# A change to a kernel

A Trainium2 kernel in raw Bass. Each change is traced through the code before it is run; then its result is given, and at the end why.

## The inputs

From the reference program:

~~~python
kernel_name = 'mk_xattn_ffn_d4_seqx_r8_9ba4a2'
~~~

The reference program's inputs, by name, type and shape:

~~~text
x: float32 [4, 256, 128]
ctx_768: float32 [4, 1601, 96]
mask_BxS_bf1: bool [4, 256]
mask_BxS2_bf1: bool [4, 1601]
mask_BxS_bk0: bool [4, 256]
L0_xattn_Wq: float32 [128, 128]
L0_xattn_Wk: float32 [96, 128]
L0_xattn_Wv: float32 [96, 128]
L0_xattn_W_film_in: float32 [128, 256]
L0_xattn_b_film_in: float32 [256]
L0_xattn_W_film_out: float32 [128, 256]
L0_xattn_b_film_out: float32 [256]
L0_xattn_g_norm_in: float32 [128]
L0_xattn_b_norm_in: float32 [128]
L0_xattn_g_norm_out: float32 [128]
L0_xattn_b_norm_out: float32 [128]
L0_xattn_g_ffn: float32 [128]
L0_xattn_b_ffn: float32 [128]
L0_xattn_W1: float32 [128, 512]
L0_xattn_b1: float32 [512]
L0_xattn_W2: float32 [512, 128]
L0_xattn_b2: float32 [128]
L0_xattn_log_dt: float32 [128]
L0_xattn_A_re: float32 [128, 64]
L0_xattn_A_im: float32 [128, 64]
L0_xattn_C_re: float32 [128, 64]
L0_xattn_C_im: float32 [128, 64]
L0_xattn_D_skip: float32 [128]
L0_xattn_mod_gate: float32 []
L0_ffn_Wq: float32 [128, 128]
L0_ffn_bq: float32 [128]
L0_ffn_Wk: float32 [128, 128]
L0_ffn_bk: float32 [128]
L0_ffn_Wv: float32 [128, 128]
L0_ffn_bv: float32 [128]
L0_ffn_Wo: float32 [128, 128]
L0_ffn_bo: float32 [128]
L0_ffn_router_w: float32 [128, 1]
L0_ffn_router_b: float32 [1]
L0_ffn_W1: float32 [4, 128, 512]
L0_ffn_b1: float32 [4, 512]
L0_ffn_W2: float32 [4, 512, 128]
L0_ffn_b2: float32 [4, 128]
L0_ffn_ln1_g: float32 [128]
L0_ffn_ln1_b: float32 [128]
L0_ffn_ln2_g: float32 [128]
L0_ffn_ln2_b: float32 [128]
L1_xattn_prompt: float32 [1, 64, 128]
L1_xattn_w_prompt: float32 [128, 96]
L1_xattn_w_img: float32 [128, 96]
L1_xattn_w_q: float32 [128, 512]
L1_xattn_w_k: float32 [96, 512]
L1_xattn_w_v: float32 [96, 512]
L1_xattn_w_out: float32 [512, 128]
L1_xattn_b_out: float32 [128]
L1_ffn_shared_w1: float32 [512, 128]
L1_ffn_shared_b1: float32 [512]
L1_ffn_shared_w2: float32 [128, 512]
L1_ffn_shared_b2: float32 [128]
L1_ffn_router_w: float32 [8, 128]
L1_ffn_router_b: float32 [8]
L1_ffn_spec_w1: float32 [8, 512, 128]
L1_ffn_spec_b1: float32 [8, 512]
L1_ffn_spec_w2: float32 [8, 128, 512]
L1_ffn_spec_b2: float32 [8, 128]
L2_xattn_Wq: float32 [128, 128]
L2_xattn_Wkv: float32 [256, 96]
L2_ffn_gate_w: float32 [128, 8]
L2_ffn_gate_b: float32 [8]
L2_ffn_w1: float32 [8, 128, 128]
L2_ffn_b1: float32 [8, 128]
L2_ffn_w2: float32 [8, 128, 128]
L2_ffn_b2: float32 [8, 128]
L2_ffn_w3: float32 [8, 128, 128]
L2_ffn_b3: float32 [8, 128]
L3_xattn_Wq: float32 [128, 128]
L3_xattn_Wk: float32 [128, 96]
L3_xattn_Wv: float32 [128, 96]
L3_xattn_Wo: float32 [128, 128]
L3_ffn_Wg: float32 [128, 8]
L3_ffn_Ws1: float32 [128, 256]
L3_ffn_Ws3: float32 [128, 256]
L3_ffn_Ws2: float32 [256, 128]
L3_ffn_We1: float32 [8, 128, 256]
L3_ffn_We3: float32 [8, 128, 256]
L3_ffn_We2: float32 [8, 256, 128]
~~~

## The kernel

This version passes the check below. Parts that the changes do not touch are left out, as marked.

~~~python
from contextlib import ExitStack
import concourse.bass as bass
from concourse import mybir
F32 = mybir.dt.float32
BF16 = mybir.dt.bfloat16
I32 = mybir.dt.int32
U32 = mybir.dt.uint32
ALU = mybir.AluOpType
ACT = mybir.ActivationFunctionType
AX = mybir.AxisListType
P = 128
B, T, D = 4, 256, 128
NT = T // P
S2, DC = 1601, 96
CT = (S2 + P - 1) // P
LAST = S2 - (CT - 1) * P
CH = 401
S2P = 4 * CH
EPS = 1e-5
TOPK, H0, DH0 = 32, 4, 32
# ... lines 21 to 25 left out
MARK = -3.0e38
# ... lines 27 to 49 left out
def build_in(nc, dram, ctx):
    def sb(name, shape, dt=F32):
        return ctx.enter_context(nc.sbuf_tensor(name, shape, dt))
    signal = {}
    def s(name):
        if name not in signal:
            signal[name] = ctx.enter_context(nc.semaphore(name))
        return signal[name]
    def lasting(name):
        return ctx.enter_context(nc.semaphore(name))
    weights_in = lasting("weights_in")
    setup_dve = lasting("setup_dve")
    setup_stage = lasting("setup_stage")
    setup_act = lasting("setup_act")
    setup_pe = lasting("setup_pe")
    kernel_out = lasting("kernel_out")
    kernel_in = lasting("kernel_in")
    pass_done = lasting("pass_done")
# ... lines 68 to 73 stand in the diff
    books = {"a": ([], {}), "b": ([], {})}
    now = ["a"]
    def put(pe, name, reader):
        order, number = books[now[0]]
        n = len(order)
        if n >= RING:
            before, count = order[n - RING]
            pe.wait_ge(s("ring_read_" + before), count)
        order.append((reader, 1 + sum(r == reader for r, _ in order)))
        number[name] = n
        return ring[:, n % RING, :]
    def full(e, name):
        number = books[now[0]][1]
        e.wait_ge(s("ring_full"), number[name] + 1)
        return ring[:, number[name] % RING, :]
    def made(e, name):
        order, number = books[now[0]]
        reader, count = order[number[name]]
        e.wait_ge(s("ring_read_" + reader), count)
    def filled(e, name):
        e.wait_ge(s("ring_full"), books[now[0]][1][name] + 1)
    resident = ["ident", "iota8", "sel", "sel2", "cF", "cG", "cols", "row1", "l0x_Wq", "l0x_Wk", "l0x_Wv",
# ... lines 96 to 98 left out
                "l3x_Wk", "l3x_Wv", "l3x_Wo", "l3f_gate"]
    w = {n: sb("w_" + n, list(dram[n].shape)) for n in resident}
# ... lines 101 to 107 stand in the diff
        r = ROW1[name]
        pick = w["ident"][0:len(ROW1), r:r + 1].to_broadcast([len(ROW1), rows])
# ... lines 110 to 116 left out
    X = sb("X", [P, NT, D])
    XN = sb("XN", [P, NT, D])
    XG = sb("XG", [P, NT, D])
    XNT = sb("XNT", [P, T])
    ctxT = sb("ctxT", [DC, N1])
# ... lines 122 to 127 left out
    XS = sb("XS", [P, B, NT, D])
    arena = sb("arena", [P, 17124])
    def carve(at, shape, dt=F32, rows=P):
        n = 1
        for k in shape:
            n *= k
        words = n if dt == F32 else (n + 1) // 2
        assert at + words <= 17124, (at, words)
        v = arena[0:rows, at:at + words]
        if dt != F32:
            v = v.bitcast(dt)[:, 0:n]
        if len(shape) == 2:
            v = v.rearrange("p (a b) -> p a b", a=shape[0])
        if len(shape) == 3:
            v = v.rearrange("p (a b c) -> p a b c", a=shape[0], b=shape[1])
        return v, at + words
    block = ctx.enter_context(nc.Block())
    def norm_vector(dve, u, src, dst=None):
        dst = XN if dst is None else dst
        for t in range(NT):
            dve.bn_stats(bn6[:, t, :], src[:, t, :]).then_inc(s("norm_stats"), 1)
        dve.wait_ge(s("norm_stats"), NT * (u + 1))
        for t in range(NT):
            dve.bn_aggr(mv[:, t, :], bn6[:, t, :]).then_inc(s("norm_var"), 1)
        dve.wait_ge(s("norm_var"), NT * (u + 1))
        dve.wait_ge(s("norm_rstd"), u + 1)
        for t in range(NT):
            dve.tensor_scalar(dst[:, t, :], src[:, t, :], mv[:, t, 0:1], rstd[:, t:t + 1],
                              ALU.subtract, ALU.mult).then_inc(s("normed"), 1)
# ... lines 157 to 161 left out
    def turn_tensor(pe, name, src, reader):
        bank = put(pe, name, reader)
        for t in range(NT):
            mm = pe.transpose(bank[:, t * P:(t + 1) * P], src[:, t, :], w["ident"][:])
        mm.then_inc(s("ring_full"), 1)
# ... lines 167 to 169 left out
    def norm_scalar(act, u, dst, affine=None):
        bank = full(act, ("norm", u))
        scale, bias = (col(affine[0]), col(affine[1])) if affine else (1.0, 0.0)
        act.activation(dst, bank[:, 0:T], ACT.Identity, scale=scale, bias=bias).then_inc(s("ring_read_act"), 1)
    def affine_vector(dve, u, g, b, dst, plus=None):
        dve.wait_ge(s("normed"), NT * (u + 1))
        G = rowb[:, ROWB[g], :].unsqueeze(1).to_broadcast([P, NT, D])
        Bb = rowb[:, ROWB[b], :].unsqueeze(1).to_broadcast([P, NT, D])
        dve.tensor_tensor(XG[:], XN[:], G, ALU.mult).then_inc(s("affine"), 1)
        n = affine_count[0] = affine_count[0] + 1
        dve.wait_ge(s("affine"), n)
        dve.tensor_tensor(dst, XG[:], Bb, ALU.add).then_inc(s("affine"), 1)
        n = affine_count[0] = affine_count[0] + 1
        dve.wait_ge(s("affine"), n)
        if plus is not None:
            dve.tensor_tensor(X[:], dst, plus, ALU.add).then_inc(s("affine"), 1)
            n = affine_count[0] = affine_count[0] + 1
            dve.wait_ge(s("affine"), n)
    affine_count = [0]
    at = 0
    s4_angle, at = carve(at, [16, P])
    s4_round, at = carve(at, [16, P])
    s4_V, at = carve(at, [16, P])
    s4_U, at = carve(at, [16, P])
    s4_amp, at = carve(at, [16, P])
# ... lines 195 to 198 left out
    for _n in scans:
        s4[_n], at = carve(at, [P])
    s4_K, _ = carve(at, [16, P], rows=16)
    KL = XG
    k_dram = nc.dram_tensor("scan_kernel", (16, 16, P), F32, kind="Internal").ap()
    def setup_sync(sp):
        for n in resident:
            sp.dma_start(w[n][:], dram[n]).then_inc(weights_in, 16)
        sp.dma_start(rowb[:], dram["rowb"].unsqueeze(0).to_broadcast([P, len(ROWB), P])).then_inc(weights_in, 16)
# ... lines 208 to 213 stand in the diff
        sp.dma_start(KL[:], k_dram.rearrange("(c a) b d -> (a b) c d", c=NT)).then_inc(kernel_in, 16)
    def setup_vector(dve):
# ... lines 216 to 224 left out
        dve.wait_ge(weights_in, 16 * n_weights)
# ... lines 226 to 233 left out
        add = lambda o, a, b: link(dve.tensor_tensor(o, a, b, ALU.add))
# ... lines 235 to 245 left out
        dve.sem_inc(setup_stage, 1)
# ... lines 247 to 272 left out
        def angles(step, shift):
# ... lines 274 to 277 left out
            dve.sem_inc(setup_stage, 1)
# ... lines 279 to 291 left out
        dve.sem_inc(setup_stage, 1)
        dve.wait_ge(setup_act, 6 + 17 + 17 + 1 + 4 + 2)
    def setup_scalar(act):
# ... lines 295 to 300 left out
        act.wait_ge(weights_in, 16 * n_weights)
# ... lines 302 to 309 left out
        link(act.activation(s4_round, s4_angle, ACT.Sin, scale=TURN))
# ... lines 311 to 313 left out
        link(act.activation(s4_round, s4_angle, ACT.Sin, scale=TURN))
# ... lines 315 to 317 left out
        link(act.activation(s4_round, s4_angle, ACT.Sin, scale=TURN))
# ... lines 319 to 325 left out
        act.activation(KF[:], acc[:].rearrange("p (a b) -> p a b", a=4), ACT.Copy).then_inc(setup_act, 1)
        act.wait_ge(setup_act, 6 + 17 + 17 + 1 + 4 + 2)
    def setup_tensor(pe):
        pe.wait_ge(weights_in, 16 * n_weights)
# ... lines 330 to 342 left out
    at = 0
    KT, at = carve(at, [S2P])
# ... lines 345 to 351 stand in the diff
    at = H0 * T + 3 * S2P
    CC, at = carve(at, [T], rows=DC)
    C0, at = carve(at, [T])
    XF, at = carve(at, [NT, D])
    Y, at = carve(at, [4, D])
    prod, at = carve(at, [4, 2 * D])
    YT, at = carve(at, [T])
    assert at <= H0 * T + 5 * S2P
    XT = sb("XT", [P, NT, D])
# ... lines 361 to 401 stand in the diff
            if n:
                pe.wait_ge(s("top_marked"), n)
                pe.wait_ge(s("l0x_exp"), n)
            for c in range(4):
                k = slice(c * CH, (c + 1) * CH)
                pe.matmul(wide[:, c, 0:CH], ones_bf[:], vmask_bf[:, k], start=True, stop=False)
# ... lines 408 to 436 stand in the diff
        pe.matmul(bank[:, 0:T], w["l0x_Wv"][:], CC, start=True, stop=True).then_inc(s("ring_full"), 1)
        made(pe, "l0x_c")
        for i, name in enumerate(("l0x_W_film_in", "l0x_W_film_out")):
            bank = put(pe, ("film", i), "act")
            for j in range(2):
                mm = pe.matmul(bank[:, j * T:(j + 1) * T], w[name][:, j * P:(j + 1) * P], C0, start=True, stop=True)
            mm.then_inc(s("ring_full"), 1)
# ... lines 444 to 446 left out
        bank = put(pe, "dft", "dve")
# ... lines 448 to 451 left out
        mm.then_inc(s("ring_full"), 1)
        pe.wait_ge(s("spectrum"), 4)
        bank = put(pe, "idft", "dve")
        for m in range(4):
            mm = pe.matmul(bank[:, 0:T], Y[:, m, :], w["cG"][:, m, :], start=m == 0, stop=m == 3)
        mm.then_inc(s("ring_full"), 1)
# ... lines 458 to 464 left out
    def turn_back(pe, name, src, reader):
        bank = put(pe, name, reader)
        for t in range(NT):
            mm = pe.transpose(bank[:, t * P:(t + 1) * P], src[:, t * P:(t + 1) * P], w["ident"][:])
        mm.then_inc(s("ring_full"), 1)
    def up_tensor(pe, name, W1, k=4):
        for i in range(2):
# ... lines 472 to 475 left out
            mm.then_inc(s("ring_full"), 1)
    def up_scalar(act, name, dst, func, bias):
        for i in range(2):
# ... lines 479 to 482 left out
            ins.then_inc(s("ring_read_act"), 1)
    def down_tensor(pe, name, bias, W2, k=4, src=None):
        src = H if src is None else src
        bank = put(pe, name, "dve")
        for t in range(NT):
            o = bank[:, t * P:(t + 1) * P]
            if bias:
                add_row(pe, o, bias, P)
# ... lines 491 to 513 stand in the diff
            if n:
                act.wait_ge(s("top_sum"), n)
            if n >= 2:
                act.wait_ge(s("top_rec"), n - 1)
            act.activation(top_e[:], top[:, n % 2, :], ACT.Exp, bias=neg_max[:, n % 2:n % 2 + 1],
                           accum_out=zsum[:, n % 2:n % 2 + 1]).then_inc(s("top_sum"), 1)
        def mean(t):
            for g0 in range(0, CT, 4):
                bank = full(act, ("l0x_mean", t, g0))
                k, n = (4, P) if g0 + 4 <= CT else (CT - g0, LAST)
                act.activation(AT[0:n, g0:g0 + k, :], bank[0:n, 0:k * P].rearrange("p (k n) -> p k n", k=k),
# ... lines 525 to 533 stand in the diff
        bank = full(act, "l0x_c")
        act.activation(C0, bank[:, 0:T], ACT.Copy).then_inc(s("ring_read_act"), 1)
        for i in range(2):
            bank = full(act, ("film", i))
            for j in range(2):
                ins = act.activation(FS[:, 2 * i + j, :], bank[:, j * T:(j + 1) * T], ACT.Identity,
                                     scale=col("gate"), bias=film_bias[:, 2 * i + j:2 * i + j + 1])
            ins.then_inc(s("ring_read_act"), 1)
        bank = full(act, "xf")
        act.activation(XF.rearrange("p t d -> p (t d)"), bank[:, 0:T], ACT.Copy).then_inc(s("ring_read_act"), 1)
        norm_scalar(act, 2, XNT[:], ("g_ffn", "b_ffn"))
        up_scalar(act, "l0x_h", H, ACT.Gelu, ("l0x_b1", 0))
# ... lines 546 to 572 stand in the diff
            ins.then_inc(s("top_step"), 1)
# ... lines 574 to 588 stand in the diff
            step(dve.max(best[:, 0:8], scores0))
            dve.tensor_scalar(neg_max[:, i:i + 1], best[:, 0:1], -1.0, None, ALU.mult).then_inc(s("top_neg"), 1)
            dve.match_replace(marked, best[:, 0:8], scores0, MARK).then_inc(s("top_marked"), 1)
            dve.wait_ge(s("top_marked"), n + 1)
            for r in range(1, TOPK // 8):
                if r == 2 and n:
                    recip(n - 1)
                step(dve.max(best[:, 8 * r:8 * r + 8], marked))
                ins = dve.match_replace(marked, best[:, 8 * r:8 * r + 8], marked, MARK)
# ... lines 598 to 604 stand in the diff
        dve.tensor_tensor(XNT1[:], XNT1[:], FS[:, 1, :], ALU.add).then_inc(s("filmed"), 1)
        bank = full(dve, "dft")
# ... lines 607 to 620 left out
        bank = full(dve, "idft")
# ... lines 622 to 626 left out
        bank = full(dve, "y_tm")
        flat = lambda v: v[:].rearrange("p t d -> p (t d)")
        dve.tensor_tensor(flat(X1), flat(XT), bank[:, 0:T], ALU.add).then_inc(s("ring_read_dve"), 1)
        made(dve, "y_tm")
        norm_vector(dve, 2, X1)
        bank = full(dve, "l0x_y")
# ... lines 633 to 639 stand in the diff
    QB, at = carve(at, [H16, T], BF16)
    VA, at = carve(at, [2 * CT, 4, 32])
    PT, at = carve(at, [3, 2 * T])
    qf, at = carve(at, [4, T])
    qr, at = carve(at, [4, T])
    q1, at = carve(at, [4, T], BF16)
    q2, at = carve(at, [4, T], BF16)
    q3, at = carve(at, [4, T], BF16)
    qa, at = carve(at, [4, T], BF16)
    qb, at = carve(at, [4, T], BF16)
    KR, at = carve(at, [2, CH])
# ... lines 651 to 687 left out
    def heads16_tensor(pe, a, N):
# ... lines 689 to 704 left out
        for step in steps:
            kind, g = step[0], step[1]
            if kind == "q":
# ... lines 708 to 710 left out
                mm.then_inc(s("ring_full"), 1)
            elif kind == "k":
                at, n = chunks[step[2]]
                bank = put(pe, (name,) + step, "dve")
                pe.matmul(bank[:, 0:n], a["Wk"][:, g, :], src[0:rows, at:at + n], start=True, stop=True).then_inc(s("ring_full"), 1)
            elif kind == "v":
# ... lines 717 to 723 left out
                mm.then_inc(s("ring_full"), 1)
# ... lines 725 to 737 left out
            elif kind == "n":
# ... lines 739 to 743 left out
                mm.then_inc(s("ring_full"), 1)
            elif kind == "s":
# ... lines 746 to 757 left out
                mm.then_inc(s("ring_full"), 1)
# ... lines 759 to 765 left out
            elif kind == "o":
# ... lines 767 to 770 left out
                mm.then_inc(s("ring_full"), 1)
        N["use"] += 1
        N["kr"] += 4 * len(chunks)
    def heads16_scalar(act, a, N):
# ... lines 775 to 777 left out
        for step in steps:
# ... lines 779 to 784 left out
            elif kind == "v":
# ... lines 786 to 793 left out
                ins.then_inc(s("ring_read_act"), 1)
            elif kind == "n":
                bank = full(act, (name,) + step)
                act.activation(nmT[:, g % 2, :], bank[0:8, 0:T], ACT.Copy).then_inc(s("ring_read_act"), 1)
            elif kind == "s":
# ... lines 799 to 803 left out
                act.activation(PT[0:r, N["s"] % 3, :], bank[0:r, :], ACT.Exp).then_inc(s("ring_read_act"), 1)
# ... lines 805 to 829 left out
                    ins = dve.tensor_scalar(qf[:, 2 * g + i, :], bank[:, i * T:(i + 1) * T], bias, a["scale"],
                                            ALU.add, ALU.mult)
# ... lines 832 to 927 left out
    FA = sb("FA", [P, NT, D])
# ... lines 929 to 988 left out
        bank = put(pe, "l0f_wo", "dve")
# ... lines 990 to 995 left out
        bank = put(pe, "l0f_key", "dve")
# ... lines 997 to 1004 left out
        bank = full(act, "l0f_aot")
# ... lines 1006 to 1017 left out
        bank = full(dve, "l0f_wo")
# ... lines 1019 to 1027 left out
        bank = full(dve, "l0f_key")
# ... lines 1029 to 1045 left out
    at = 0
    K1, at = carve(at, [2, N1])
    K1b, at = carve(at, [2, N1 + 1], BF16)
    V1, at = carve(at, [2 * CT1, 2, DH1 + 1])
    Q1m, at = carve(at, [H1, T])
    Q1b, at = carve(at, [H1, T], BF16)
    PT1, at = carve(at, [3, 2 * T])
    O1, at = carve(at, [NT, H1 * DH1])
    O1T, at = carve(at, [4, T])
# ... lines 1055 to 1076 left out
    def l1x_tensor(pe, N):
# ... lines 1078 to 1094 left out
        for step in plan8():
# ... lines 1096 to 1135 left out
            elif kind == "s":
# ... lines 1137 to 1143 left out
                pe.matmul(bank[0:r, :], K1[:, m % 2, k * P:k * P + r], Q1m[:, 2 * m:2 * m + 2, :],
                          start=False, stop=True).then_inc(s("ring_full"), 1)
# ... lines 1146 to 1152 left out
        for t in range(NT):
# ... lines 1154 to 1156 left out
            mm.then_inc(s("ring_full"), 1)
        made(pe, ("l1x_ot", 1))
        down_tensor(pe, "l1x_y", "b_out", w["l1x_w_out"], src=O1T)
    def l1x_scalar(act, N):
        norm_scalar(act, 7, XNT[:])
        n = 0
        for step in plan8():
# ... lines 1164 to 1167 left out
            if kind == "i":
                act.activation(ctxT[:, S2 + NPR:N1], bank[0:DC, 0:T], ACT.Copy).then_inc(s("ring_read_act"), 1)
            elif kind == "q":
                for i in range(2):
                    ins = act.activation(Q1m[:, 2 * m + i, :], bank[:, 0:T], ACT.Copy, scale=col("half", i))
                ins.then_inc(s("ring_read_act"), 1)
            elif kind == "k":
                a, k = chunks1[step[2]]
                act.activation(K1[:, m % 2, a:a + k], bank[:, 0:k], ACT.Copy).then_inc(s("ring_read_act"), 1)
            elif kind == "v":
# ... lines 1178 to 1181 left out
                ins.then_inc(s("ring_read_act"), 1)
            elif kind == "n":
                act.activation(nm1T[:, m % 2, :], bank[0:4, 0:T], ACT.Copy).then_inc(s("ring_read_act"), 1)
            elif kind == "s":
# ... lines 1186 to 1188 left out
                act.activation(PT1[0:r, n % 3, :], bank[0:r, :], ACT.Exp).then_inc(s("ring_read_act"), 1)
                n += 1
        for t in range(NT):
            bank = full(act, ("l1x_ot", t))
            act.activation(O1T[:, :, t * P:(t + 1) * P], bank.rearrange("p (m n) -> p m n", m=4), ACT.Copy).then_inc(s("ring_read_act"), 1)
    def l1x_gpsimd(pool, N):
# ... lines 1195 to 1197 left out
        for step in plan8():
# ... lines 1199 to 1202 left out
            elif kind == "n":
# ... lines 1204 to 1208 left out
                hi, whole = (v[:].rearrange("p (t j) -> p t j", t=NT) for v in (nm1_hi, nm1))
                pool.tensor_copy(nm1_2[:, :, 0:2], hi).then_inc(s("nm1"), 1)
                pool.tensor_tensor(nm1_2[:, :, 2:4], whole, hi, ALU.subtract).then_inc(s("nm1"), 1)
    def l1x_vector(dve, N):
        norm_vector(dve, 7, X)
        n_max = 0
        for step in plan8():
# ... lines 1216 to 1228 left out
            elif kind == "n":
                dve.wait_ge(s("max1"), n_max)
                dve.tensor_reduce(nm1[:], mx1[:, m % 2], AX.X, ALU.max, negate=True).then_inc(s("neg1"), 1)
            elif kind == "e":
                dve.wait_ge(s("pv1"), CT1 * (m + 1))
                sums = acc[:, 0:4 * (DH1 + 1)].rearrange("p (a d) -> p a d", a=4)
                dve.reciprocal(orec1[:], sums[:, :, DH1]).then_inc(s("orec1"), 1)
# ... lines 1236 to 1243 left out
        bank = full(dve, "l1x_y")
        flat = lambda v: v[:].rearrange("p t d -> p (t d)")
        dve.tensor_tensor(flat(X), flat(X), bank[:, 0:T], ALU.add).then_inc(s("ring_read_dve"), 1)
# ... lines 1247 to 1272 left out
    def logits_tensor(pe, name, W, bias_at, reader="dve"):
        bank = put(pe, name, reader)
# ... lines 1275 to 1279 left out
        mm.then_inc(s("ring_full"), 1)
# ... lines 1281 to 1293 left out
    def l1f_vector(dve, N):
        norm_vector(dve, 8, X)
        bank = full(dve, "l1f_lg")
# ... lines 1297 to 1304 left out
        link(dve.tensor_reduce(csum[:], comb[:, :, 1:9], AX.X, ALU.add))
        link(dve.reciprocal(crec[:], csum[:]))
# ... lines 1307 to 1309 left out
        experts_vector(dve, "l1f", N)
        dve.tensor_tensor(X[:], X[:], FA[:], ALU.add).then_inc(s("x_l1f"), 1)
# ... lines 1312 to 1321 stand in the diff
        made(pe, ("norm", 9))
        heads16_tensor(pe, L2X, N)
    def l2x_scalar(act, N):
        norm_scalar(act, 9, XNT[:])
        heads16_scalar(act, L2X, N)
# ... lines 1327 to 1336 stand in the diff
            dve.tensor_scalar(XN[:, t, :], XG[:, t, :], pmask[:, t:t + 1], None, ALU.mult).then_inc(s("masked"), 1)
        heads16_vector(dve, L2X, N)
        made(dve, ("l2x", "o", 3))
        dve.tensor_tensor(X[:], X[:], AO[:], ALU.add).then_inc(s("x_l2x"), 1)
        dve.wait_ge(s("x_l2x"), 1)
    at = 0
    HA, at = carve(at, [8, T])
    HB, at = carve(at, [8, T])
    YE, at = carve(at, [8, NT * D])
    GL, at = carve(at, [T], rows=8)
    GE, at = carve(at, [T], rows=8)
# ... lines 1348 to 1353 left out
    def l2f_tensor(pe, N):
        norm_tensor(pe, 10)
        made(pe, ("norm", 10))
        bank = put(pe, "l2f_lg", "act")
        pe.matmul(bank[0:8, 0:T], w["l2f_gate"][:], XNT[:], start=True, stop=True).then_inc(s("ring_full"), 1)
        for e in range(0, 8, 2):
# ... lines 1360 to 1362 left out
            mm.then_inc(s("ring_full"), 1)
        for e in range(0, 8, 2):
# ... lines 1365 to 1368 left out
            mm.then_inc(s("ring_full"), 1)
        for e in range(0, 8, 2):
# ... lines 1371 to 1377 left out
            mm.then_inc(s("ring_full"), 1)
        pe.wait_ge(s("l2f_gate"), 3)
        bank = put(pe, "l2f_p", "dve")
        for t in range(NT):
            mm = pe.transpose(bank[:, 8 * t:8 * t + 8], GE[:, t * P:(t + 1) * P], w["ident"][0:8, 0:8])
        mm.then_inc(s("ring_full"), 1)
        pe.wait_ge(s("l2f_w"), 1)
        bank = put(pe, "l2f_ind", "act")
        for t in range(NT):
            mm = pe.transpose(bank[0:8, t * P:(t + 1) * P], ind[:, t, :], w["ident"][:])
        mm.then_inc(s("ring_full"), 1)
# ... lines 1389 to 1393 left out
    def l2f_scalar(act, N, b):
        norm_scalar(act, 10, XNT[:])
        bank = full(act, "l2f_lg")
        act.activation(GL, bank[0:8, 0:T], ACT.Identity, bias=col("gate_b", 0, slice(0, 8))).then_inc(s("ring_read_act"), 1)
        act.wait_ge(s("l2f_gate"), 1)
        act.activation(GE, GL, ACT.Exp, bias=gm[:], accum_out=gs[:]).then_inc(s("l2f_exp"), 1)
        for layer, dst, bias in ((1, HA, "l2f_b1"), (2, HB, "l2f_b2")):
            for e in range(0, 8, 2):
# ... lines 1402 to 1404 left out
                ins.then_inc(s("ring_read_act"), 1)
        for e in range(0, 8, 2):
            bank = full(act, ("l2f_3", e))
            act.activation(YE[:, e:e + 2, :].rearrange("p e n -> p (e n)"), bank, ACT.Relu).then_inc(s("ring_read_act"), 1)
        bank = full(act, "l2f_ind")
        act.activation(INDT[:, bass.ds(b, 1), :].rearrange("p o t -> p (o t)"), bank[0:8, 0:T], ACT.Copy).then_inc(s("ring_read_act"), 1)
    def l2f_gpsimd(pool, N):
        norm_gpsimd(pool, 10)
    def l2f_vector(dve, N, b):
        norm_vector(dve, 10, X)
        made(dve, "l2f_lg")
        dve.tensor_reduce(gm[:], GL, AX.X, ALU.max, negate=True).then_inc(s("l2f_gate"), 1)
        dve.wait_ge(s("l2f_exp"), 1)
        dve.reciprocal(gr[:], gs[:]).then_inc(s("l2f_gate"), 1)
        dve.wait_ge(s("l2f_gate"), 2)
        dve.tensor_scalar(GE, GE, gr[:], None, ALU.mult).then_inc(s("l2f_gate"), 1)
        bank = full(dve, "l2f_p")
# ... lines 1422 to 1427 left out
        dve.tensor_copy(XS[:, bass.ds(b, 1)].rearrange("p o t d -> p (o t) d"), X[:]).then_inc(s("l2f_end"), 1)
        dve.wait_ge(s("l2f_end"), 2)
        made(dve, "l2f_ind")
    L3X = dict(name="l3x", nk=S2, rows=DC, src=ctxT, Wq=w["l3x_Wq"], Wk=w["l3x_Wk"], Wv=w["l3x_Wv"], bq=None, bk=None,
# ... lines 1432 to 1440 stand in the diff
        made(pe, "v8")
        bank = put(pe, "l2f_out", "dve")
        for t in range(NT):
            mm = pe.matmul(bank[:, t * P:(t + 1) * P], IT[:, t * P:(t + 1) * P], V8[:], start=True, stop=True)
# ... lines 1445 to 1451 stand in the diff
        made(pe, "l3x_aot")
        bank = put(pe, "l3x_wo", "dve")
        for t in range(NT):
            mm = pe.matmul(bank[:, t * P:(t + 1) * P], AOT[:, t * P:(t + 1) * P], w["l3x_Wo"][:], start=True, stop=True)
        mm.then_inc(s("ring_full"), 1)
    def l3_scalar(act, N, b):
        act.activation(IT[:], INDT[:, bass.ds(b, 1), :].rearrange("p o t -> p (o t)"), ACT.Copy).then_inc(s("indT"), 1)
        bank = full(act, "v8")
        act.activation(V8[:], bank[0:8, 0:P], ACT.Copy).then_inc(s("ring_read_act"), 1)
        norm_scalar(act, 0, XNT[:])
        heads16_scalar(act, L3X, N)
        bank = full(act, "l3x_aot")
        act.activation(AOT[:], bank[:, 0:T], ACT.Copy).then_inc(s("ring_read_act"), 1)
# ... lines 1465 to 1467 left out
    def l3_vector(dve, N, b):
        bank = full(dve, "l2f_out")
# ... lines 1470 to 1474 left out
        bank = full(dve, "l3x_wo")
        flat = lambda v: v[:].rearrange("p t d -> p (t d)")
        dve.tensor_tensor(flat(X), flat(X), bank[:, 0:T], ALU.add).then_inc(s("ring_read_dve"), 1)
        made(dve, "l3x_wo")
    G3 = sb("G3", [P, 2, 2, T])
    def l3f_tensor(pe, N):
# ... lines 1481 to 1484 left out
        def up(e):
            pe.wait_ge(s(f"expert_in{e % SLOTS}"), 16 * (e // SLOTS + 1))
            for part, reader in ((0, "act"), (1, "dve")):
# ... lines 1488 to 1491 left out
                mm.then_inc(s("ring_full"), 1)
# ... lines 1493 to 1501 left out
    def l3f_scalar(act, N):
        norm_scalar(act, 1, XNT[:])
        bank = full(act, "l3f_lg")
        act.activation(le[:].rearrange("p t d -> p (t d)"), bank[:, 0:16], ACT.Exp, scale=-1.0).then_inc(s("ring_read_act"), 1)
        for e in range(AFF["l3f"][1]):
            bank = full(act, ("l3f_up", e, 0))
            if e >= 2:
                made(act, ("l3f_up", e - 2, 1))
# ... lines 1510 to 1516 stand in the diff
        link(dve.tensor_scalar(le[:], le[:], 1.0, None, ALU.add))
        link(dve.reciprocal(lg[:], le[:]))
        best_two(dve, link)
        link(dve.tensor_tensor(comb[:, :, 1:9], lg[:], ind[:], ALU.mult))
        link(dve.tensor_reduce(csum[:], comb[:, :, 1:9], AX.X, ALU.add))
        link(dve.reciprocal(crec[:], csum[:]))
        for t in range(NT):
            link(dve.tensor_scalar(comb[:, t, 1:9], comb[:, t, 1:9], crec[:, t:t + 1], 1.0 / 3.0, ALU.mult, ALU.mult))
        link(dve.memset(comb[:, :, 0:1], 1.0 / 3.0))
        flat = lambda v: v.rearrange("p m t -> p (m t)")
        count = AFF["l3f"][1]
        def out(e):
            bank = full(dve, ("expert_y", e))
            if e:
                dve.wait_ge(s("summed"), N["sum"])
                made(dve, ("expert_y", e - 1))
            for t in range(NT):
                y, c = bank[:, t * P:(t + 1) * P], comb[:, t, e:e + 1]
                if e:
                    ins = dve.scalar_tensor_tensor(FA[:, t, :], y, c, FA[:, t, :], ALU.mult, ALU.add)
                else:
                    ins = dve.tensor_scalar(FA[:, t, :], y, c, None, ALU.mult)
                if t == 0:
                    ins.then_inc(s("summed"), 1)
                    N["sum"] += 1
            ins.then_inc(s("ring_read_dve"), 1)
        for e in range(count + 1):
            if e < count:
                bank = full(dve, ("l3f_up", e, 1))
                made(dve, ("l3f_up", e, 0))
                dve.tensor_tensor(flat(H2[:, e % 2, 0:2, :]), flat(G3[:, e % 2]), bank, ALU.mult).then_inc(s("ring_read_dve"), 1)
            if e:
# ... lines 1549 to 1555 stand in the diff
            e.wait_ge(pass_done, 5 * b)
            e.sem_inc(pass_cleared, 1)
            for sem in list(signal.values()):
                e.sem_clear(sem)
            e.sem_inc(pass_cleared, 1)
        e.wait_ge(pass_cleared, 2 * b)
        e.sem_inc(pass_left, 1)
    @block.tensor
    def _(pe):
        setup_tensor(pe)
# ... lines 1566 to 1572 stand in the diff
            l2x_tensor(pe, N)
            l2f_tensor(pe, N)
            leave(pe, b)
# ... lines 1576 to 1582 stand in the diff
    def _(sp):
# ... lines 1584 to 1609 stand in the diff
            l2x_scalar(act, N)
            l2f_scalar(act, N, b - 1)
            leave(act, b)
        now[0] = "b"
        with act.Fori(B + 1, 2 * B + 1) as b:
            N = counts()
            l3_scalar(act, N, b - (B + 1))
# ... lines 1617 to 1619 left out
    def _(pool):
# ... lines 1621 to 1631 left out
        with pool.Fori(B + 1, 2 * B + 1) as b:
# ... lines 1633 to 1637 left out
    def _(dve):
        setup_vector(dve)
# ... lines 1640 to 1657 stand in the diff
    f = np.arange(256)[None, :].astype(np.float64)
    ang = 2 * np.pi * t * f / 512
    fwd = np.concatenate([np.cos(ang), -np.sin(ang)], 1)
    fwd[:, 256] = np.cos(np.pi * t[:, 0])
    inv = np.concatenate([2 * np.cos(ang.T), -2 * np.sin(ang.T)], 0) / 512
    inv[0] = 1 / 512
    inv[256] = np.cos(np.pi * t[:, 0]) / 512
    cF = fwd.reshape(2, 128, 512).transpose(1, 0, 2)
    cG = inv.reshape(4, 128, 256).transpose(1, 0, 2)
    ident = np.eye(128)
# ... lines 1668 to 1722 left out
def _layout(np, w):
# ... lines 1724 to 1735 stand in the diff
        m["l0x_" + n] = c(w["L0_xattn_" + n])
    m["l0x_W2"] = c(w["L0_xattn_W2"].reshape(4, 128, 128).transpose(1, 0, 2))
    for n in ("A_re", "A_im", "C_re", "C_im"):
        m["l0x_" + n] = c(np.concatenate([w["L0_xattn_" + n].T] * 2, 0))
    m["l0x_log_dt"] = c(w["L0_xattn_log_dt"].reshape(1, 128))
# ... lines 1741 to 1745 left out
    both = lambda a, b: c(np.concatenate([a, b], -1))
    m["l0f_E"] = both(w["L0_ffn_W1"], w["L0_ffn_W2"].reshape(4, 4, 128, 128).transpose(0, 2, 1, 3).reshape(4, 128, 512))
# ... lines 1748 to 1777 left out
def kernel(**inputs):
# ... lines 1779 to 1783 left out
    dram = {k: nc.dram_tensor("in_" + k, a.shape, mybir.dt.from_np(a.dtype), kind="ExternalInput").ap()
            for k, a in arrays.items()}
    dram["out"] = nc.dram_tensor("out_x", (4, 2, 128, 128), F32, kind="ExternalOutput").ap()
# ... lines 1787 to 1789 left out
~~~

## The check

Each version is built for the chip and then run in the instruction-level simulator with its race detector on. The run must end, and the outputs must be finite and agree with the reference within bounds. A version can fail by a data race, a semaphore race, a deadlock, NaN or inf, wrong values, a read of memory that it has not written, or a refusal by the build. The simulator fills memory that was never written with NaN and refuses most reads of bytes that still belong to an earlier tile.

## Change 1, to the kernel above

~~~diff
--- before.py
+++ after.py
@@ -68,6 +68,9 @@
     pass_cleared = lasting("pass_cleared")
     pass_left = lasting("pass_left")
     out_stored = lasting("out_stored")
+    ctx_in = lasting("ctx_in")
+    ctx_tm_in = lasting("ctx_tm_in")
+    mask_in = lasting("mask_in")
     wide = ctx.enter_context(nc.psum_tensor("wide", [P, 4, 512], F32))
     ring = ctx.enter_context(nc.psum_tensor("ring", [P, RING, 512], F32))
     acc = ctx.enter_context(nc.psum_tensor("acc", [P, 512], F32))
@@ -101,7 +104,7 @@
     rowb = sb("rowb", [P, len(ROWB), P])
     cols, row1 = w["cols"], w["row1"]
     scans = ("l0x_A_re", "l0x_A_im", "l0x_C_re", "l0x_C_im", "l0x_log_dt")
-    n_weights = len(resident) + 1 + len(scans)
+    n_weights = len(resident) + 4 + len(scans)
     def col(name, i=0, rows=slice(0, P)):
         return cols[rows, COLS[name][0] + i:COLS[name][0] + i + 1]
     def add_row(pe, out, name, n, a=0, rows=P):
@@ -208,6 +211,12 @@
         for n in scans:
             src = dram[n] if n != "l0x_log_dt" else dram[n].to_broadcast([P, P])
             sp.dma_start(s4[n], src).then_inc(weights_in, 16)
+        sp.dma_start(XS[:], dram["x"]).then_inc(weights_in, 16)
+        sp.dma_start(tmask_int[:], dram["tmask"]).then_inc(weights_in, 16)
+        sp.dma_start(pmask_int[:], dram["pmask"]).then_inc(weights_in, 16)
+        context_in(sp, 0)
+        vision_mask_in(sp, 0)
+        context_tm_in(sp, 0)
         sp.wait_ge(setup_act, 6 + 17 + 17 + 1 + 4)
         sp.dma_start(k_dram, s4_K).then_inc(kernel_out, 16)
         sp.wait_ge(kernel_out, 16)
@@ -345,7 +354,7 @@
     QM, at = carve(at, [H0, T])
     W0, at = carve(at, [2, S2P])
     E0, at = carve(at, [2, S2P])
-    M0, at = carve(at, [H0, S2P])
+    A0, at = carve(at, [NT, S2P])
     AT, at = carve(at, [CT, P])
     at = H0 * T + S2P
     FS, at = carve(at, [4, T])
@@ -361,41 +370,42 @@
     ctx_tm = sb("ctx_tm", [P, CT, DC])
     vmask_int = sb("vmask_int", [1, S2], I32)
     vmask_bf = sb("vmask_bf", [1, S2P], BF16)
-    tmask_int = sb("tmask_int", [P, NT], I32)
+    tmask_int = sb("tmask_int", [P, B, NT], I32)
     tmask = sb("tmask", [P, NT])
+    pmask_int = sb("pmask_int", [P, B, NT], I32)
     top = sb("top", [P, 2, TOPK])
     top_e = sb("top_e", [P, TOPK])
     neg_max = sb("neg_max", [P, 2])
     zsum = sb("zsum", [P, 2])
     zrec = sb("zrec", [P, 2])
-    DG = sb("DG", [P, H0, P])
+    share = sb("share", [P, 2])
     XNT1 = sb("XNT1", [P, T])
     X1 = sb("X1", [P, NT, D])
     X2 = sb("X2", [P, NT, D])
     as4 = lambda v: v.rearrange("p (c n) -> p c n", c=4)
     scores0 = wide[:, :, 0:CH]
     n_top = NT * H0
-    def l0x_sync(sp, b):
-        sp.dma_start(X[:], dram["x"][bass.ds(b, 1)].rearrange("o p t d -> p (o t) d")).then_inc(s("x_in"), 16)
-        sp.dma_start(ctxT[:, 0:S2], dram["ctxT"][bass.ds(b, 1)].rearrange("o p n -> p (o n)")).then_inc(s("ctx_in"), 16)
-        sp.dma_start(vmask_int[:], dram["vmask"][bass.ds(b, 1)].rearrange("o p n -> p (o n)")).then_inc(s("mask_in"), 16)
-        sp.dma_start(tmask_int[:], dram["tmask"][bass.ds(b, 1)].rearrange("o p t -> p (o t)")).then_inc(s("mask_in"), 16)
+    def context_in(sp, b):
+        sp.dma_start(ctxT[:, 0:S2], dram["ctxT"][bass.ds(b, 1)].rearrange("o p n -> p (o n)")).then_inc(ctx_in, 16)
+    def vision_mask_in(sp, b):
+        sp.dma_start(vmask_int[:], dram["vmask"][bass.ds(b, 1)].rearrange("o p n -> p (o n)")).then_inc(mask_in, 16)
+    def context_tm_in(sp, b):
         whole = dram["ctx"][bass.ds(b, 1), 0:(CT - 1) * P, :].rearrange("o (c p) d -> p (o c) d", p=P)
-        sp.dma_start(ctx_tm[:, 0:CT - 1, :], whole).then_inc(s("ctx_tm_in"), 16)
+        sp.dma_start(ctx_tm[:, 0:CT - 1, :], whole).then_inc(ctx_tm_in, 16)
         rest = dram["ctx"][bass.ds(b, 1), (CT - 1) * P:S2, :].rearrange("o p d -> p (o d)")
-        sp.dma_start(ctx_tm[0:LAST, CT - 1, :], rest).then_inc(s("ctx_tm_in"), 16)
-    def l0x_tensor(pe, N):
+        sp.dma_start(ctx_tm[0:LAST, CT - 1, :], rest).then_inc(ctx_tm_in, 16)
+    def l0x_tensor(pe, N, b):
+        pe.wait_ge(ctx_in, 16 * b)
+        for c in range(4):
+            bank = put(pe, ("l0x_k", c), "act")
+            pe.matmul(bank[:, 0:CH], w["l0x_Wk"][:], ctxT[:, c * CH:(c + 1) * CH],
+                      start=True, stop=True).then_inc(s("ring_full"), 1)
         norm_tensor(pe, 0, XT)
         norm_tensor(pe, 1)
         made(pe, ("norm", 0))
         bank = put(pe, "l0x_q", "act")
         pe.matmul(bank[:, 0:T], w["l0x_Wq"][:], XNT[:], start=True, stop=True).then_inc(s("ring_full"), 1)
-        pe.wait_ge(s("ctx_in"), 16)
-        for c in range(4):
-            bank = put(pe, ("l0x_k", c), "act")
-            pe.matmul(bank[:, 0:CH], w["l0x_Wk"][:], ctxT[:, c * CH:(c + 1) * CH],
-                      start=True, stop=True).then_inc(s("ring_full"), 1)
-        made(pe, ("l0x_k", 3))
+        made(pe, "l0x_q")
         pe.wait_ge(s("vmask"), 1)
         def scores(t, h):
             n = t * H0 + h
@@ -408,29 +418,28 @@
                 mm = pe.matmul(wide[:, c, 0:CH], QM[:, h, t * P:(t + 1) * P], KT[:, k], start=False, stop=True)
             mm.then_inc(s("top_scores"), 1)
         def mean(t):
-            pe.wait_ge(s("diagonal"), H0 * (t + 1))
             if t:
+                pe.wait_ge(s("last_share"), 1)
                 pe.wait_ge(s("l0x_mixed"), t)
+            else:
+                pe.wait_ge(s("shared"), H0)
             for g0 in range(0, CT, 4):
                 bank = put(pe, ("l0x_mean", t, g0), "act")
                 for g in range(g0, min(g0 + 4, CT)):
                     n = tile_rows(g, S2)
-                    for h in range(H0):
-                        mm = pe.matmul(bank[0:n, (g - g0) * P:(g - g0 + 1) * P], M0[:, h, g * P:g * P + n],
-                                       DG[:, h, :], start=h == 0, stop=h == H0 - 1)
+                    mm = pe.transpose(bank[0:n, (g - g0) * P:(g - g0 + 1) * P], A0[:, t, g * P:g * P + n], w["ident"][:])
                 mm.then_inc(s("ring_full"), 1)
             made(pe, ("l0x_mean", t, 12))
-            pe.wait_ge(s("ctx_tm_in"), 32)
+            pe.wait_ge(ctx_tm_in, 32 * b)
             for g in range(CT):
                 n = tile_rows(g, S2)
                 mm = pe.matmul(acc[0:DC, t * P:(t + 1) * P], ctx_tm[0:n, g, :], AT[0:n, g, :],
                                start=g == 0, stop=g == CT - 1)
             mm.then_inc(s("l0x_mixed"), 1)
-        for t in range(NT):
-            for h in range(H0):
-                scores(t, h)
-                if (t, h) == (1, 0):
-                    mean(0)
+        for n in range(n_top):
+            scores(*divmod(n, H0))
+            if n == H0 + 2:
+                mean(0)
         mean(1)
         pe.wait_ge(s("l0x_cc"), 1)
         bank = put(pe, "l0x_c", "act")
@@ -491,23 +500,23 @@
             for m in range(k):
                 mm = pe.matmul(o, src[:, m, t * P:(t + 1) * P], W2[:, m, :], start=m == 0 and not bias, stop=m == k - 1)
         mm.then_inc(s("ring_full"), 1)
-    def l0x_scalar(act, N):
+    def l0x_scalar(act, N, b):
+        for c in range(4):
+            bank = full(act, ("l0x_k", c))
+            act.activation(KT[:, c * CH:(c + 1) * CH], bank[:, 0:CH], ACT.Copy).then_inc(s("ring_read_act"), 1)
         norm_scalar(act, 0, XNT[:])
         norm_scalar(act, 1, XNT1[:], ("g_norm_in", "b_norm_in"))
-        act.wait_ge(s("mask_in"), 32)
+        act.wait_ge(mask_in, 16 * b)
         act.activation(vmask_bf[:, 0:S2], vmask_int[:], ACT.Copy, scale=MASKED, bias=-MASKED).then_inc(s("vmask"), 1)
         bank = full(act, "l0x_q")
         for h in range(H0):
             ins = act.activation(QM[:, h, :], bank[:, 0:T], ACT.Copy, scale=col("head4", h))
         ins.then_inc(s("ring_read_act"), 1)
-        for c in range(4):
-            bank = full(act, ("l0x_k", c))
-            act.activation(KT[:, c * CH:(c + 1) * CH], bank[:, 0:CH], ACT.Copy).then_inc(s("ring_read_act"), 1)
         def exps(n):
             act.wait_ge(s("top_neg"), n + 1)
             act.wait_ge(s("top_marked"), n + 1)
             if n >= 2:
-                act.wait_ge(s("kept"), n - 1)
+                act.wait_ge(s("shared"), n - 1)
             act.activation(as4(E0[:, n % 2, :]), scores0, ACT.Exp, bias=neg_max[:, n % 2:n % 2 + 1]).then_inc(s("l0x_exp"), 1)
         def sums(n):
             act.wait_ge(s("top_done"), n + 1)
@@ -525,9 +534,14 @@
                                ACT.Copy).then_inc(s("ring_read_act"), 1)
         for n in range(n_top):
             exps(n)
+            if n:
+                act.wait_ge(s("kept"), n)
+                act.wait_ge(s("top_rec"), n)
+                i = (n - 1) % 2
+                act.activation(E0[:, i, :], E0[:, i, :], ACT.Copy, scale=share[:, i:i + 1]).then_inc(s("scaled"), 1)
+            if n == H0 + 1:
+                mean(0)
             sums(n)
-            if n == H0:
-                mean(0)
         mean(1)
         act.wait_ge(s("l0x_mixed"), 2)
         act.activation(CC, acc[0:DC, 0:T], ACT.Copy).then_inc(s("l0x_cc"), 1)
@@ -546,27 +560,28 @@
     def l0x_gpsimd(pool, N):
         norm_gpsimd(pool, 0)
         norm_gpsimd(pool, 1)
-        for n in range(n_top):
+        for n in range(n_top - 1):
             t, h = divmod(n, H0)
-            if n == H0:
-                pool.wait_ge(s("l0x_mixed"), 1)
             pool.wait_ge(s("top_done"), n + 1)
-            pool.tensor_scalar(M0[:, h, :], W0[:, n % 2, :], MARK, None, ALU.is_equal).then_inc(s("kept_mask"), 1)
+            pool.wait_ge(s("l0x_exp"), n + 1)
+            i = n % 2
+            pool.tensor_scalar(W0[:, i, :], W0[:, i, :], MARK, None, ALU.is_equal).then_inc(s("kept_mask"), 1)
             pool.wait_ge(s("kept_mask"), n + 1)
-            pool.wait_ge(s("l0x_exp"), n + 1)
-            pool.tensor_tensor(M0[:, h, :], M0[:, h, :], E0[:, n % 2, :], ALU.mult).then_inc(s("kept"), 1)
-            pool.wait_ge(s("top_rec"), n + 1)
-            pool.tensor_scalar(DG[:, h, :], w["ident"][:], zrec[:, n % 2:n % 2 + 1], tmask[:, t:t + 1],
-                               ALU.mult, ALU.mult).then_inc(s("diagonal"), 1)
+            pool.tensor_tensor(E0[:, i, :], W0[:, i, :], E0[:, i, :], ALU.mult).then_inc(s("kept"), 1)
+            pool.wait_ge(s("scaled"), n + 1)
+            if h:
+                pool.tensor_tensor(A0[:, t, :], A0[:, t, :], E0[:, i, :], ALU.add).then_inc(s("shared"), 1)
+            else:
+                pool.tensor_copy(A0[:, t, :], E0[:, i, :]).then_inc(s("shared"), 1)
+            pool.wait_ge(s("shared"), n + 1)
         norm_gpsimd(pool, 2)
         norm_gpsimd(pool, 3)
-    def l0x_vector(dve, N):
-        dve.wait_ge(s("x_in"), 16)
-        norm_vector(dve, 0, X, XT)
+    def l0x_vector(dve, N, b):
+        x = XS[:, bass.ds(b - 1, 1)].rearrange("p o t d -> p (o t) d")
+        norm_vector(dve, 0, x, XT)
         dve.wait_ge(s("normed"), NT)
         norm_vector(dve, 1, XT)
-        dve.wait_ge(s("mask_in"), 32)
-        dve.tensor_scalar(tmask[:], tmask_int[:], 1.0 / H0, None, ALU.mult).then_inc(s("tmask"), 1)
+        dve.tensor_scalar(tmask[:], tmask_int[:, bass.ds(b - 1, 1)].rearrange("p o t -> p (o t)"), 1.0 / H0, None, ALU.mult).then_inc(s("tmask"), 1)
         steps = [0]
         def step(ins):
             steps[0] += 1
@@ -574,15 +589,18 @@
             dve.wait_ge(s("top_step"), steps[0])
         def recip(n):
             dve.wait_ge(s("top_sum"), n + 1)
+            dve.reciprocal(zrec[:, n % 2:n % 2 + 1], zsum[:, n % 2:n % 2 + 1]).then_inc(s("top_z"), 1)
+            dve.wait_ge(s("top_z"), n + 1)
             if n >= 2:
-                dve.wait_ge(s("diagonal"), n - 1)
-            dve.reciprocal(zrec[:, n % 2:n % 2 + 1], zsum[:, n % 2:n % 2 + 1]).then_inc(s("top_rec"), 1)
+                dve.wait_ge(s("scaled"), n - 1)
+            dve.tensor_tensor(share[:, n % 2:n % 2 + 1], zrec[:, n % 2:n % 2 + 1], tmask[:, n // H0:n // H0 + 1],
+                              ALU.mult).then_inc(s("top_rec"), 1)
         dve.wait_ge(s("tmask"), 1)
         for n in range(n_top):
             i = n % 2
             best, marked = top[:, i, :], as4(W0[:, i, :])
             if n >= 2:
-                dve.wait_ge(s("kept_mask"), n - 1)
+                dve.wait_ge(s("kept"), n - 1)
                 dve.wait_ge(s("top_sum"), n - 1)
                 dve.wait_ge(s("l0x_exp"), n - 1)
             dve.wait_ge(s("top_scores"), n + 1)
@@ -598,7 +616,16 @@
                 if r < TOPK // 8 - 1:
                     step(ins)
             ins.then_inc(s("top_done"), 1)
+        dve.wait_ge(s("top_done"), n_top)
+        dve.wait_ge(s("l0x_exp"), n_top)
+        last = E0[:, (n_top - 1) % 2, :]
+        dve.scalar_tensor_tensor(last, W0[:, (n_top - 1) % 2, :], MARK, last, ALU.is_equal, ALU.mult).then_inc(s("last_kept"), 1)
         recip(n_top - 1)
+        dve.wait_ge(s("last_kept"), 1)
+        dve.wait_ge(s("top_rec"), n_top)
+        dve.wait_ge(s("shared"), n_top - 1)
+        dve.scalar_tensor_tensor(A0[:, 1, :], last, share[:, (n_top - 1) % 2:(n_top - 1) % 2 + 1], A0[:, 1, :],
+                                 ALU.mult, ALU.add).then_inc(s("last_share"), 1)
         made(dve, ("film", 1))
         dve.tensor_tensor(XNT1[:], XNT1[:], FS[:, 0, :], ALU.mult).then_inc(s("filmed"), 1)
         dve.wait_ge(s("filmed"), 1)
@@ -633,7 +660,7 @@
         dve.tensor_tensor(flat(X2), flat(X1), bank[:, 0:T], ALU.add).then_inc(s("ring_read_dve"), 1)
         made(dve, "l0x_y")
         norm_vector(dve, 3, X2)
-        affine_vector(dve, 3, "g_norm_out", "b_norm_out", XG[:], X[:])
+        affine_vector(dve, 3, "g_norm_out", "b_norm_out", XG[:], x)
     at = 0
     KS, at = carve(at, [3, 1602], BF16)
     QA, at = carve(at, [H16, T], BF16)
@@ -1312,10 +1339,7 @@
         dve.wait_ge(s("x_l1f"), 1)
     L2X = dict(name="l2x", nk=S2, rows=DC, src=ctxT, Wq=w["l2x_Wq"], Wk=w["l2x_Wk"], Wv=w["l2x_Wv"], bq=None, bk=None,
                bv=None, scale=float(DH16) ** -0.5, after=("masked", 2), last_o=("l0f", "o", 3), last_n=("l0f", "n", 3))
-    pmask_int = sb("pmask_int", [P, NT], I32)
     pmask = sb("pmask", [P, NT])
-    def l2x_sync(sp, b):
-        sp.dma_start(pmask_int[:], dram["pmask"][bass.ds(b, 1)].rearrange("o p t -> p (o t)")).then_inc(s("pmask_in"), 16)
     def l2x_tensor(pe, N):
         pe.wait_ge(s("masked"), 2)
         turn_tensor(pe, ("norm", 9), XN, "act")
@@ -1327,10 +1351,9 @@
     def l2x_gpsimd(pool, N):
         norm_gpsimd(pool, 9)
         heads16_gpsimd(pool, L2X, N)
-    def l2x_vector(dve, N):
+    def l2x_vector(dve, N, b):
         norm_vector(dve, 9, X, XG)
-        dve.wait_ge(s("pmask_in"), 16)
-        dve.tensor_copy(pmask[:], pmask_int[:]).then_inc(s("pmask"), 1)
+        dve.tensor_copy(pmask[:], pmask_int[:, bass.ds(b, 1)].rearrange("p o t -> p (o t)")).then_inc(s("pmask"), 1)
         dve.wait_ge(s("pmask"), 1)
         dve.wait_ge(s("normed"), NT * 10)
         for t in range(NT):
@@ -1432,9 +1455,7 @@
                bv=None, scale=float(DH16) ** -0.5, after=None, last_o=None, last_n=None)
     V8 = sb("V8", [8, D])
     IT = sb("IT", [8, T])
-    def l3_sync(sp, b):
-        sp.dma_start(ctxT[:, 0:S2], dram["ctxT"][bass.ds(b, 1)].rearrange("o p n -> p (o n)")).then_inc(s("ctx_in"), 16)
-    def l3_tensor(pe, N):
+    def l3_tensor(pe, N, b):
         bank = put(pe, "v8", "act")
         pe.transpose(bank[0:8, 0:P], VACC[:], w["ident"][:]).then_inc(s("ring_full"), 1)
         pe.wait_ge(s("indT"), 1)
@@ -1445,7 +1466,7 @@
         mm.then_inc(s("ring_full"), 1)
         norm_tensor(pe, 0)
         made(pe, ("norm", 0))
-        pe.wait_ge(s("ctx_in"), 16)
+        pe.wait_ge(ctx_in, 16 * b)
         heads16_tensor(pe, L3X, N)
         made(pe, ("l3x", "o", 3))
         turn_tensor(pe, "l3x_aot", AO, "act")
@@ -1510,7 +1531,7 @@
             act.activation(G3[:, e % 2].rearrange("p m t -> p (m t)"), bank, ACT.Silu).then_inc(s("ring_read_act"), 1)
     def l3f_gpsimd(pool, N):
         norm_gpsimd(pool, 1)
-    def l3f_vector(dve, N):
+    def l3f_vector(dve, N, b):
         norm_vector(dve, 1, X)
         made(dve, "l3f_lg")
         link = chain(dve, "l3f_route")
@@ -1549,7 +1570,8 @@
                 out(e - 1)
         dve.wait_ge(s("summed"), N["sum"])
         made(dve, ("expert_y", count - 1))
-        dve.tensor_tensor(X[:], X[:], FA[:], ALU.add).then_inc(s("x_out"), 1)
+        dve.wait_ge(out_stored, 16 * (b - B))
+        dve.tensor_tensor(XG[:], X[:], FA[:], ALU.add).then_inc(s("x_out"), 1)
     def leave(e, b, clears=False):
         e.sem_inc(pass_done, 1)
         if clears:
@@ -1566,7 +1588,7 @@
         now[0] = "a"
         with pe.Fori(1, B + 1) as b:
             N = counts()
-            l0x_tensor(pe, N)
+            l0x_tensor(pe, N, b)
             l0f_tensor(pe, N)
             l1x_tensor(pe, N)
             l1f_tensor(pe, N)
@@ -1576,7 +1598,7 @@
         now[0] = "b"
         with pe.Fori(B + 1, 2 * B + 1) as b:
             N = counts()
-            l3_tensor(pe, N)
+            l3_tensor(pe, N, b)
             l3f_tensor(pe, N)
             leave(pe, b)
     @block.sync
@@ -1584,26 +1606,35 @@
         setup_sync(sp)
         now[0] = "a"
         with sp.Fori(1, B + 1) as b:
-            l0x_sync(sp, b - 1)
-            l2x_sync(sp, b - 1)
             experts_sync(sp, "l0f")
+            sp.wait_ge(s("vmask"), 1)
+            vision_mask_in(sp, b)
+            sp.wait_ge(s("l0x_mixed"), NT)
+            context_tm_in(sp, b)
             experts_sync(sp, "l1f")
+            filled(sp, ("l2x", "k", 3, 3))
+            filled(sp, ("l2x", "v", 3))
+            context_in(sp, b)
             leave(sp, b)
+        sp.sem_inc(out_stored, 16)
         now[0] = "b"
         with sp.Fori(B + 1, 2 * B + 1) as b:
-            l3_sync(sp, b - (B + 1))
             experts_sync(sp, "l3f")
+            filled(sp, ("l3x", "k", 3, 3))
+            filled(sp, ("l3x", "v", 3))
+            context_in(sp, b - B)
             sp.wait_ge(s("x_out"), 1)
-            sp.dma_start(dram["out"][bass.ds(b - (B + 1), 1)].rearrange("o t p d -> p (o t) d"), X[:]).then_inc(s("out_done"), 16)
-            sp.wait_ge(s("out_done"), 16)
+            sp.dma_start(dram["out"][bass.ds(b - (B + 1), 1)].rearrange("o t p d -> p (o t) d"), XG[:]).then_inc(out_stored, 16)
             leave(sp, b)
+        sp.wait_ge(out_stored, 16 * (B + 1))
+        sp.wait_ge(ctx_in, 16 * (2 * B + 1))
     @block.scalar
     def _(act):
         setup_scalar(act)
         now[0] = "a"
         with act.Fori(1, B + 1) as b:
             N = counts()
-            l0x_scalar(act, N)
+            l0x_scalar(act, N, b)
             l0f_scalar(act, N)
             l1x_scalar(act, N)
             l1f_scalar(act, N)
@@ -1640,18 +1671,18 @@
         now[0] = "a"
         with dve.Fori(1, B + 1) as b:
             N = counts()
-            l0x_vector(dve, N)
+            l0x_vector(dve, N, b)
             l0f_vector(dve, N)
             l1x_vector(dve, N)
             l1f_vector(dve, N)
-            l2x_vector(dve, N)
+            l2x_vector(dve, N, b - 1)
             l2f_vector(dve, N, b - 1)
             leave(dve, b, clears=True)
         now[0] = "b"
         with dve.Fori(B + 1, 2 * B + 1) as b:
             N = counts()
             l3_vector(dve, N, b - (B + 1))
-            l3f_vector(dve, N)
+            l3f_vector(dve, N, b)
             leave(dve, b, clears=True)
 def _constants(np):
     t = np.arange(256)[:, None].astype(np.float64)
@@ -1724,12 +1755,13 @@
     c = lambda a: np.ascontiguousarray(a)
     ft = lambda a: c(a.reshape(a.shape[:-2] + (-1, 128, a.shape[-1])))
     m = {}
-    m["x"] = c(w["x"].reshape(4, 2, 128, 128).transpose(0, 2, 1, 3))
-    ctx = w["ctx_768"]
+    m["x"] = c(w["x"].reshape(4, 2, 128, 128).transpose(2, 0, 1, 3))
+    again = lambda a: c(np.concatenate([a, a[0:1]], 0))
+    ctx = again(w["ctx_768"])
     m["ctxT"] = c(ctx.transpose(0, 2, 1))
     m["ctx"] = c(ctx)
-    m["vmask"] = w["mask_BxS2_bf1"].astype(np.int32).reshape(4, 1, 1601)
-    tok = lambda a: c(a.astype(np.int32).reshape(4, 2, 128).transpose(0, 2, 1))
+    m["vmask"] = again(w["mask_BxS2_bf1"].astype(np.int32).reshape(4, 1, 1601))
+    tok = lambda a: c(a.astype(np.int32).reshape(4, 2, 128).transpose(2, 0, 1))
     m["tmask"] = tok(w["mask_BxS_bf1"])
     m["pmask"] = tok(w["mask_BxS_bk0"])
     for n in ("Wq", "Wk", "Wv", "W_film_in", "W_film_out", "W1"):
~~~

### Trace

1. Diff inventory.
   - New lasting semaphores `ctx_in`, `ctx_tm_in`, `mask_in`; `n_weights` gains 3.
   - `setup_sync` preloads `XS`, `tmask_int`, `pmask_int` and the first contexts.
   - Arena: `M0` [4,S2P] becomes `A0` [2,S2P]; `DG` becomes `share`.
   - `l0x_tensor`: `l0x_k` moves first, `mean` becomes transposes, `mean(0)` follows scores 6.
   - `l0x_scalar`: same ring order, new `scaled` op, `mean(0)` at n=5.
   - `l0x_gpsimd`: in-place mask, `kept`, `shared`, 7 trips.
   - `l0x_vector`: `x` from `XS`, `top_z`, `share`, last head.
   - `l2x`: `pmask` taken by index. `l3`/`l3f`: result into `XG`, `out_stored`.
   - Sync prefetches; host layouts are transposed or extended to 5 batches.

2. Setup counts. `rowb` plus `XS`, `tmask_int` and `pmask_int` is 4, matching `len(resident) + 4`. `m["x"]` is (128,4,2,128) and fits `XS` [P,B,NT,D]; `tok` gives (128,4,2) and fits [P,B,NT]. DVE waits `16 * n_weights` before its first read of any of them.

3. Context counts. Setup raises `ctx_in` to 16; pass 1 waits 16. SP issues index 1 only after `filled` for the last l2x k and v, so PE's reads have completed. Pass 4 loads index 4, the repeated batch 0, reaching 80; pass 5 waits `16 * b` = 80. Pass 5 loads index 1 for pass 6; pass 8 loads index 4, reaching 144 = `16 * (2 * B + 1)`. The largest index is 4 in a 5-batch tensor. `ctx_tm_in` goes 32, 64, ... with reload after `l0x_mixed` 2. `mask_in` goes 16, 32, ... with reload after `vmask`. No later DMA can fill an earlier wait, since each is issued after that wait's consumer.

4. The names in `filled` come from `books`. The tensor block is traced before the sync block, so `("l2x","k",3,3)` can be found; the exact v step tuple lies in left-out lines.

5. Does early `l0x_k` break an order? Ring order on PE is k0..k3, norm 0, norm 1, q; ACT reads k0..k3, norm 0, norm 1, q. `made(pe, "l0x_q")` also covers `KT`, because the Trainium skill's PSUM page calls ScalarE's queue strict FIFO. `KT` sits at arena 0..1604, over setup scratch. ACT passed `setup_act` 47, behind the store of `s4_K` and the reload of `KL`. On later passes the barrier separates it from `HA`. The k=3 matmul reads `ctxT` columns 1601..1603, written in left-out lines; the print does not show whether PE's order after that writer relied on norm 0. This remains a small doubt.

6. Arena offsets: W0 2628..5836, E0 5836..9044, A0 9044..12252, AT 12252..13916, inside 17124. FS lies on W0 and CC on E0. ACT writes CC after `l0x_mixed` 2, which follows `last_share`, and that follows the last reads of W0 and E0. No overlap in time.

7. Selection, n=0 and n=1. ACT exps(0), sums(0); DVE in trip 1 at r=2 runs recip(0) after `top_sum` 1. Pool makes kept 1 after `top_done` 1 and `l0x_exp` 1. ACT in trip 1 waits `kept` 1 and `top_rec` 1, scales E0[0] and raises `scaled` to 1. Pool copies it into A0[:,0] and `shared` is 1. The chain is acyclic.

8. Reuse at n=2. DVE rewrites W0[0] after `kept` 1, whose op was the last reader of the in-place mask. ACT rewrites E0[0] after `shared` 1. `share[0]` is rewritten in recip(2) after `scaled` 1. `zsum[0]` is rewritten after `top_rec` 1, later than `top_z`. The zrec read after write waits on `top_z`; the skill's VectorE page says that the DRAIN does not make a same-engine read-after-write safe.

9. Does moving `mean(0)` lock anything? ACT at n=5 does exps(5), scales head 4 (`scaled` 5), then blocks for the mean bank. PE's scores(6) needs `top_marked` 6 and `l0x_exp` 6, both reached. PE then needs `shared` 4, available from `scaled` 4. ACT drains the ring banks and does sums(5). DVE's trip 6 waits `kept` 5, which Pool gives, and its recip(5) waits `top_sum` 6, given after the mean. PE's scores(7) needs exps(6), reached next; exps(6) needs `shared` 5, from `scaled` 5. No cycle.

10. Last head. Pool stops after index 6: `kept` 7, `scaled` 7, `shared` 7. DVE waits `top_done` 8 and `l0x_exp` 8, masks E0[1] itself, runs recip(7) with `scaled` 6, then waits `last_kept`, `top_rec` 8 and `shared` 7 before adding into A0[:,1]. PE's mean(1) waits `last_share` 1 and `l0x_mixed` 1. A0[:,1] starts with a copy at h=0, so no unwritten bytes are read.

11. Mean values. The old sum of mask·exp·zrec·tmask over heads equals A0, with `share` = zrec·tmask. A transpose of [P,n] gives [n,P] in the bank, as before. All operands are fp32. GpSimd touches only SBUF; W0, E0 and A0 start at partition 0. The wide banks are guarded by `top_marked` and `l0x_exp`: exps waits the DVE read, and the next scores waits both.

12. `x` and `XS`. Pass b reads slot b-1 for norm 0 and for the residual; l2f overwrites the same slot at the end. X is first written by the affine add, and no printed l0x line reads it earlier.

13. Output. `sem_inc(out_stored, 16)`: pass 5 waits 16, pass 6 waits 32 (first store), pass 8 waits 64, and the final wait is 80 = 16 + 4·16. XG is rewritten only after the prior store in the printed phase-b lines. The skill's DMA page advises a semaphore at 0 on first DMA use; here it holds 16. The sum still separates the stores, because each is issued after the preceding DVE wait. This is a second risk. DVE's clear of `x_out` follows SP's wait through `pass_done`.

14. Weighing: no certain fault follows. The riskiest new access is the in-place E0 buffer shared by ACT, Pool and DVE, closed by `act.wait_ge(s("shared"), n - 1)` together with `scaled`. Residual doubts are the early k read of the `ctxT` tail and the nonzero `out_stored`. The forecast is a pass.

Verdict before the run: it passes the check (chance of passing: 77 in 100).

### Result

The version failed with a semaphore race.

~~~text
SemaphoreRace: The program ends on core 0 but no engine of the core is ordered after these semaphore increments. Wait for each on core 0 before the program ends (a plain Pool drain also waits for Pool's own DMAs):
  semaphore $112 ctx_tm_in: SP (I-4508) (incremented it to 160)
  semaphore $113 mask_in: SP (I-4497) (incremented it to 80)
~~~

## Trying a fix

The message names two increments that nothing waits for before the program ends: `ctx_tm_in` reaching 160 and `mask_in` reaching 80. Setup loads index 0, raising them to 32 and 16. Each of the four passes of the first `sp.Fori` then adds 32 and 16, through `context_tm_in(sp, b)` and `vision_mask_in(sp, b)`, so they end at 160 and 80. The readers' last waits, in pass 4, are `32 * b` = 128 and `16 * b` = 64. Later passes wait on neither semaphore. The change set this off by prefetching one pass ahead; its closing waits cover `out_stored` and `ctx_in` only. A repair that adds waits must wait for the full final counts. SP's end, beside those waits, needs no per-pass test and keeps the prefetch; `ctx_in`, at 144, is already covered.

~~~diff
--- before.py
+++ after.py
@@ -1629,4 +1629,6 @@
         sp.wait_ge(out_stored, 16 * (B + 1))
         sp.wait_ge(ctx_in, 16 * (2 * B + 1))
+        sp.wait_ge(ctx_tm_in, 32 * (B + 1))
+        sp.wait_ge(mask_in, 16 * (B + 1))
     @block.scalar
     def _(act):
~~~

With B = 4 the new waits ask for 160 and 80, exactly the final values, so SP is ordered after every load and neither wait can stall: both semaphores are lasting and no pass clears them. The DMAs were issued before phase b and depend on nothing later. No space or ring count changes. The remaining risk is a fault that the end-of-program report hid, such as a wrong value; that is judged small. Chance of passing: 88 in 100.

The patched version passed the check.

The run confirms that both closing waits can be met and that the program's end is now ordered after both increments; the patched version was not run on a chip. The patch cures the fault and gives up neither the prefetch nor an overlap between passes. The two waits were added together, so neither was tested alone.

## Why change 1 failed

Before the change each context and mask load was waited for, at its full count, in the pass that issued it, so none of them was left without a reader.

On a chip harm is unlikely (not run). The unwaited data is never read. The Trainium skill's DMA page says a semaphore increment lands only after every earlier write of its SDMA engine. The final output store has 128 partitions, so likely uses all 16 engines, and it is waited in full.

The trace in hindsight. Step 3 fell short. For `ctx_in` it carried the sum to 144 and matched the closing wait. For the other two it wrote "`ctx_tm_in` goes 32, 64, ..." and "`mask_in` goes 16, 32, ...", and stopped. It checked each reload against its consumer, which holds, but never set the last increment against the last wait. Step 13 did the closing sum for `out_stored` (80), and the two semaphores missing from SP's closing waits went unnoticed. Two printed lines would have shown it: `sp.wait_ge(ctx_in, 16 * (2 * B + 1))` covers a last prefetch that has no consumer, and `context_tm_in(sp, b)` in pass 4 is the same case. Step 14 therefore ranked the wrong risks, and its "no certain fault follows" and its forecast of a pass are false.

The two doubts it kept, the early k read of the `ctxT` tail and `out_stored` holding 16 at its first DMA, are not in the message. The patched version has both and passes the check. For the second, the DMA page advises 0 at first use; this was not run on a chip.

To carry over. When loads become prefetches one trip ahead, compute each DMA semaphore's final value and check that some engine is ordered after its last increment before the program ends; a wait for that full value does this. Do it for every prefetched semaphore, not only those that already have a closing wait. The rule in the message does not speak of prefetches, so for DMA increments it is not limited to them.
